# A change to a kernel

A Trainium2 kernel in raw Bass. Each change is traced through the code before it is run; then its result is given, and at the end why.

## The inputs

From the reference program:

~~~python
kernel_name = 'mk_lm_tower_d1_tok_ids2048_r4_e46c6d'
~~~

The reference program's inputs, by name, type and shape:

~~~text
x: int32 [16, 256]
L0_tok_emb_table: float32 [128, 512]
L0_tok_norm_weight: float32 [512]
L0_tok_proj_weight: float32 [512, 512]
L0_attn_Wq: float32 [512, 512]
L0_attn_Wk: float32 [512, 512]
L0_attn_Wv: float32 [512, 512]
L0_attn_Wo: float32 [512, 512]
L0_attn_gamma: float32 [32]
L0_attn_beta: float32 [32]
L0_ffn_SU_ug: float32 [512]
L0_ffn_SU_dp: float32 [2048]
L0_ffn_Wscale_ug: float32 [4096]
L0_ffn_Wscale_dp: float32 [512]
L0_ffn_W_up: float32 [2048, 512]
L0_ffn_W_gate: float32 [2048, 512]
L0_ffn_W_down: float32 [512, 2048]
~~~

## The kernel

This version passes the check below. Parts that the changes do not touch are left out, as marked.

~~~python
from contextlib import ExitStack
import concourse.bass as bass
from concourse import mybir
ALU = mybir.AluOpType
ACT = mybir.ActivationFunctionType
AX = mybir.AxisListType
F32 = mybir.dt.float32
F16 = mybir.dt.float16
I32 = mybir.dt.int32
U32 = mybir.dt.uint32
P = 128
SLOTS = 32
# ... lines 13 to 25 left out
DOWN_SQUARES = (4, 3, 3, 2, 2, 2)
# ... lines 27 to 30 left out
HADA_BESIDE = (11, 12, 13, 14, 15, 16, 16, 17, 17, 18, 18, 19, 19, 20, 21, 22)
DOWN_ORDER = (3, 2, 0, 1)
SUMS_AT = (4, 8, 12, 15)
ROWS_AT = (17, 19, 21, 23)
WO_AT = (18, 20, 22, 24)
X_LOW_AT = (20, 22, 24, 26)
X_MIX_AT = (23, 25, 27, 29)
FETCH_AT = {0: ((1, 0), (1, 1)), 1: ((1, 2), (1, 3)), 3: ((2, 0), (2, 1)), 4: ((2, 2), (2, 3)),
            7: ((3, 0), (3, 1)), 8: ((3, 2), (3, 3))}
NEXT_AT = (12, 14, 18, 25)
HEADS_AT0 = (4, 8, 12, 16)
O_AT0 = (5, 9, 13, 16)
O_FLIP_AT0 = (6, 10, 14, 17)
# ... lines 44 to 50 stand in the diff
B11, B21, B22, T1, T2, T3, T4 = range(7)
def units_before(s):
    return [UNIT_AT.index(s)] if s in UNIT_AT else []
def units_beside(s):
    return [TURNED + 2 * s, TURNED + 2 * s + 1] if s < UNITS_BESIDE else []
def down_squares(s):
    first = sum(DOWN_SQUARES[:s])
    return range(first, first + DOWN_SQUARES[s]) if s < len(DOWN_SQUARES) else ()
def down_splits(s):
    return [v for v in range(16) if SPLIT_BESIDE[v] == s]
def down_hadas(s):
    return [v for v in range(16) if HADA_BESIDE[v] == s]
def fetched(n, q, m):
    if q == 0:
        return 0, 4 * (n - 2) + m
    return 1 + m, 3 * (n - 2) + q - 1
def by_matmul(n):
    return isinstance(n, int) and n < 2
def later(n, slots):
# ... lines 70 to 75 stand in the diff
    return isinstance(n, int) and n == 0
def tower(nc, x, emb, norm_w, proj_w, wq, wk, wv, wo, gamma, beta, su_ug, su_dp, wsc_ug, wsc_dp,
          w_up, w_gate, w_down, c_square, c_half, c_column, out):
    VOCAB, D = emb.shape
    BATCH, SEQ = x.shape
    DH = gamma.shape[0]
    H = D // DH
    INTER = w_up.shape[0]
    DC = D // P
    FT = INTER // P
    T = 512
    NB = BATCH * SEQ // T
    QUADS = H // 4
# ... lines 89 to 92 left out
    assert VOCAB == P and SEQ == 256 and D == 512 and DH == 32 and FT == 16 and T == 2 * SEQ
# ... lines 94 to 101 left out
    with ctx:
# ... lines 103 to 107 left out
        att_tables = [nc.dram_tensor(f"att_table{q}", [VOCAB, 8 * P], F16, kind="Internal").ap() for q in range(QUADS)]
        products = nc.dram_tensor("products", [FT, P, 2 * 7 * 2 * P], F16, kind="Internal").ap()
        products_in = products.rearrange("f p (l c) -> p f l c", l=2)
# ... lines 111 to 113 left out
        val = sb("val", [P, 2, H, DH + 1], F16)
# ... lines 115 to 125 left out
        oT = sb("oT", [P, QUADS, 2, T], F16)
# ... lines 127 to 142 left out
        wide = sb("wide", [P, D])
# ... lines 144 to 180 left out
        nw_col, gamma_col, beta_col = cnt[:, 192:196], cnt[:, 196:197], cnt[0:DH, 197:198]
        prm, nw_rows = wide[0:52, 0:128], wide[64:68, 0:128]
# ... lines 183 to 185 left out
        beta_rows = late[0:DH, 0:512]
# ... lines 187 to 189 left out
        held = [wg[:, o:o + 3584].rearrange("p (l q k f) -> p l q k f", l=2, q=7, k=2) for o in HELD_AT]
# ... lines 191 to 211 left out
        banks = [ctx.enter_context(nc.psum_tensor(f"bank{i}", [P, 512], F32)) for i in range(8)]
# ... lines 213 to 216 left out
        HEADS = [banks[6 + i][:, 0:8 * (DH + 1)].rearrange("p (i d) -> p i d", d=DH + 1) for i in range(2)]
        WIDE_HEADS = [banks[4 + m][:, 0:8 * (DH + 1)].rearrange("p (j l d) -> p j l d", j=4, l=2) for m in range(4)]
# ... lines 219 to 230 left out
        ids_land idc_land hrow_land stored
# ... lines 232 to 236 left out
        gu_ss gu_rn gu_pow gu_scaled turned st_diag st_scaled st_hi st_lo st_low turn_land0 turn_land1 turn_land2
# ... lines 238 to 241 left out
        heads_ready den_done rden_done vl_copied o_summed o_done oh_done ol_done o_flipped oT_done
        wo_ready h1_done bn_done mv_done ve_done rstd_done xs_done xa_done xm_done xh_done xl_done
        flip_ready xc_done xhada_ready xThi_done xT_done
        direct_stored sums_stored chain_ready p3_ready seen corner_done xt_done
        gate_ready up_ready silu_done a_done ah_done al_done y_ready y_done y_last_done""".split()
        S = {n: sem(n) for n in names}
# ... lines 248 to 277 left out
        def p_pair(n, h):
            if by_matmul(n):
                return p16_odd if first(n) and h // 4 % 2 else p16
            return PB[h // 4 % 2]
        def feeding(b, f):
            return FT * b + (f - 2 * FT)
# ... lines 284 to 290 left out
        def staged_low(f):
            return UNITS - TURNED + f + 1
# ... lines 293 to 299 left out
        def _(sp):
# ... lines 301 to 307 left out
            def gu_load(n):
                w, g = (w_up if n % 2 else w_gate), n // 2
                rows_of_tile = w[512 * g:512 * g + 512, :].rearrange("(i p) d -> p i d", p=P)
                nc.sync.dma_start(raw[n], rows_of_tile).then_inc(S[f"gu_land{n}"], 16)
# ... lines 312 to 325 left out
            sp.wait_ge(S["qk_ready"], 1)
            down_load(0)
            sp.wait_ge(S["qk_ready"], 2)
            down_load(1)
            def load_ids_rows(n):
                sp.wait_ge(S["c_land"], 16)
                sp.wait_ge(S["onehotT_ready"], n)
                nc.sync.dma_start(ids_b[:, :], x_rows[n:n + 1, :].broadcast_to([P, T])).then_inc(S["ids_land"], 16)
            def store_tables():
                sp.wait_ge(S["a_lo"], 4)
                for q in range(QUADS):
                    nc.sync.dma_start(att_tables[q].rearrange("t (l h v) -> t l h v", l=2, v=P),
                                      att[:, :, 4 * q:4 * q + 4, :]).then_inc(S["tab_stored"], 16)
            def load_gather_ids(n):
                sp.wait_ge(S["c_land"], 16)
                nc.sync.dma_start(ids_p[:, :], x_cols[n, :, :]).then_inc(S["idp_land"], 16)
            def p_turn(n, q, m):
                way, g = fetched(n, q, m)
                sp.wait_ge(S[f"pg_land{way}"], 16 * g + 16)
                if n == 2 and q == 0 and m == 0:
                    sp.wait_ge(S["tab_stored"], 64)
                    sp.wait_ge(S["picked"], 2 * H)
                if n == 2 and q == 1 and m == 0:
                    sp.wait_ge(S["heads_ready"], 2 * QUADS)
                elif m == 0 and (n, q) != (2, 0):
                    sp.wait_ge(S["heads_ready"], QUADS * n + q - 1)
                nc.sync.dma_start_transpose(PB[q % 2][:, :, :, m * P:(m + 1) * P].rearrange("p l j t -> p (l j) t"),
                                            stages[way]).then_inc(S[f"pt_land{way}"], 16)
            def load_ids_columns(n):
                sp.wait_ge(S["c_land"], 16)
                sp.wait_ge(S["hrow_land"], 64 * n)
                nc.sync.dma_start(ids_c[:, :], x_cols[n, :, :]).then_inc(S["idc_land"], 16)
            def unit_turn(x):
                if x < UNITS:
                    sp.wait_ge(S["st_low"], x - TURNED + 1)
                else:
                    sp.wait_ge(S["st_lo"], x - UNITS + TURNED + 1)
                nc.sync.dma_start_transpose(unit_home(x), stage_of(x).rearrange("p l d -> p (l d)"))\
                    .then_inc(turning(x), 16)
            def o_turn(n, q):
                if q == 0:
                    sp.wait_ge(S["wo_ready"], 4 * n)
                sp.wait_ge(S["ol_done"], QUADS * n + q + 1)
                nc.sync.dma_start_transpose(oT[:, q, :, :].rearrange("p l (m t) -> p (l m) t", t=P),
                                            o16.rearrange("p l d -> p (l d)")).then_inc(S["oT_land"], 16)
            def x_turn(n, m):
                sp.wait_ge(S["xl_done"], 4 * n + m + 1)
                sp.wait_ge(S["xhada_ready"], 4 * n + m)
                nc.sync.dma_start_transpose(xn16.rearrange("p (k t) -> p k t", t=P),
                                            x16.rearrange("p l d -> p (l d)")).then_inc(S["xn_land"], 16)
            def store(b, m):
                sp.wait_ge(S["c_land"], 16)
                if m < 3:
                    sp.wait_ge(S["y_done"], 3 * b + m + 1)
# ... lines 380 to 385 stand in the diff
            def first_block():
                for s in range(SUMS_AT[3] + 1):
                    for x in units_beside(s) + [UNITS + v for v in down_splits(s)]:
                        unit_turn(x)
                    if s in (13, 15):
                        p_turn(2, 0, (s - 13) // 2)
                    if s - 1 in SUMS_AT:
                        o_turn(1, SUMS_AT.index(s - 1))
                last_unit_turns(16)
                o_turn(1, 3)
                last_unit_turns(17)
                p_turn(2, 0, 2)
                for m in range(4):
                    x_turn(1, m)
                p_turn(2, 0, 3)
                load_ids_columns(2)
                for m in range(4):
                    store(0, m)
            def block_io(b, n):
                for q in range(QUADS):
# ... lines 406 to 416 stand in the diff
                for m in range(4):
# ... lines 418 to 426 stand in the diff
            load_gather_ids(2)
# ... lines 428 to 433 stand in the diff
            sp.wait_ge(S["h_stored"], 16)
        @block.gpsimd
        def _(pool):
            steps = [0]
            def link(ins):
                steps[0] += 1
                ins.then_inc(S["pool_step"], 1)
                pool.wait_ge(S["pool_step"], steps[0])
            link(nc.gpsimd.memset(mhalf[:, :], -0.5))
            link(nc.gpsimd.memset(centre, 0.0))
            for j in range(4):
                r = slice(DH * j, DH * j + DH)
                last = nc.gpsimd.memset(centre[r, DH * j:DH * j + DH], -1.0 / DH)
# ... lines 447 to 476 left out
            def unit_low(x):
                pool.wait_ge(S["st_hi"], x + 1)
                nc.gpsimd.tensor_tensor(stage_of(x)[:, 1, :], unit_raw(x), stage_of(x)[:, 0, :], ALU.subtract)\
                    .then_inc(S["st_low"], 1)
# ... lines 481 to 496 left out
                if not (n == 2 and (q == 1 or q == 0 and m == 0)):
                    pool.wait_ge(S[f"pt_land{way}"], 16 * g)
                nc.gpsimd.indirect_dma_start(stages[way], None, att_tables[q],
                                             bass.IndirectOffsetOnAxis(ids_p[:, m:m + 1].bitcast(U32), axis=0))\
                    .then_inc(S[f"pg_land{way}"], 16)
            def fetch(n, s):
                for q, m in FETCH_AT.get(s, ()) if n > 1 else ():
                    gather(n, q, m)
                if s in NEXT_AT and n < NB - 1:
                    gather(n + 1, 0, NEXT_AT.index(s))
            def head_low(n, q):
                pool.wait_ge(S["oh_done"], QUADS * n + q + 1)
# ... lines 509 to 515 stand in the diff
                    m = ROWS_AT.index(s)
                    pool.wait_ge(S["h_stored"], 16)
                    pool.wait_ge(S["oT_land"], 16 * QUADS * n)
                    pool.wait_ge(S["h1_done"], 4 * n + m)
                    nc.gpsimd.indirect_dma_start(h_row[:, :], None, h_table,
                                                 bass.IndirectOffsetOnAxis(ids_c[:, m:m + 1].bitcast(U32), axis=0))\
                        .then_inc(S["hrow_land"], 16)
                if s in wo_at:
                    m = wo_at.index(s)
                    pool.wait_ge(S["ve_done"], 4 * n + m + 1)
                    power(rstd[:, m:m + 1], ve[:, m:m + 1]).then_inc(S["rstd_done"], 1)
            def feed(b, s):
                if s < FT:
# ... lines 529 to 532 left out
            def prep_low(f):
                _, sums, halves_of = prep_home(f)
                pool.wait_ge(S["st_hi"], staged(f))
                nc.gpsimd.tensor_tensor(halves_of[:, 1, :], sums, halves_of[:, 0, :], ALU.subtract).then_inc(S["st_low"], 1)
# ... lines 537 to 539 left out
            for s in range(SLOTS0):
# ... lines 541 to 546 left out
                if s in FIRST_ROWS_AT:
                    first_row(FIRST_ROWS_AT.index(s))
# ... lines 549 to 560 left out
            for s in range(SLOTS):
                fetch(1, s)
                if s - 1 in SUMS_AT:
                    head_low(1, SUMS_AT.index(s - 1))
# ... lines 565 to 578 left out
            for b in range(2, NB - 1):
# ... lines 580 to 585 left out
            for s in range(1, SLOTS):
                feed(NB - 1, s - 1)
        @block.vector
        def _(dve):
# ... lines 590 to 685 left out
            def ids(n):
                if by_matmul(n):
# ... lines 688 to 698 left out
                if by_matmul(n):
                    dve.wait_ge(S["heads_ready"], QUADS * n)
                for c in range(4):
                    last = nc.vector.tensor_scalar((onehot0 if by_matmul(n) else onehot)[:, c, :], iota_row, ids_f[:, c:c + 1], None, ALU.is_equal)
# ... lines 703 to 707 left out
            nc.vector.memset(val[:, 0, :, DH:DH + 1], 1.0)
            nc.vector.memset(val[:, 1, :, DH:DH + 1], 0.0).then_inc(S["v_lo"], 1)
            dve.wait_ge(S["gb_land"], 32)
            dve.wait_ge(S["blk_set"], 1)
            blocks_of = gamma_all.rearrange("p (a j) -> p a j", j=DH)
            gamma_of = gb[:, 0:DH].rearrange("p (a j) -> p a j", a=1).broadcast_to([P, 4, DH])
            link(nc.vector.tensor_tensor(blocks_of, ident.rearrange("p (a j) -> p a j", j=DH), gamma_of, ALU.mult))
            link(nc.vector.reduce_sum(gamma_col, gamma_all, AX.X))
            link(nc.vector.tensor_tensor(gamma_all[0:DH, 0:DH], ident[0:DH, 0:DH], gb[0:DH, DH:2 * DH], ALU.mult))
            link(nc.vector.reduce_sum(beta_col, gamma_all[0:DH, 0:DH], AX.X))
            link(nc.vector.tensor_tensor(centre, centre, ident, ALU.add))
            nc.vector.tensor_scalar(gamma_centre, centre, gamma_col, None, ALU.mult).then_inc(S["gm_ready"], 1)
            nc.vector.tensor_scalar(beta_rows.rearrange("p (h j) -> p h j", j=DH),
                                    centre[0:DH, 0:DH].rearrange("p (a j) -> p a j", a=1).broadcast_to([DH, H, DH]),
# ... lines 722 to 747 left out
            def heads(v, n=H):
                return v.rearrange("p (h d) -> p h d", d=DH)
            def per_head(v):
                return v.rearrange("p (h a) -> p h a", a=1).broadcast_to([P, H, DH])
            def features(i):
# ... lines 753 to 755 left out
                nc.vector.tensor_scalar(var, var, 1.0 / DH, 1e-5, ALU.mult, ALU.add).then_inc(S["pow_asked"], 1)
# ... lines 757 to 776 left out
            def val_low():
                dve.wait_ge(S["v_hi"], 1)
                nc.vector.scalar_tensor_tensor(val[:, 1, :, 0:DH], heads(QKV[2][:, :]), V_TOP, val[:, 0, :, 0:DH],
# ... lines 780 to 799 left out
            def product(n, s):
                if s < H:
                    i = H * n + s
                    if by_matmul(n):
# ... lines 804 to 826 left out
            def wide_head_rows(n, q):
                i = QUADS * n + q
                dve.wait_ge(S["vl_copied"], i - 2 * QUADS + 1)
                for m in range(4):
                    z = WIDE_HEADS[m][:, :, 0, DH:DH + 1].rearrange("p h a -> p (h a)")
# ... lines 832 to 835 left out
                for m in range(4):
                    part = wide[:, 128 * m:128 * m + 128].rearrange("p (j d) -> p j d", d=DH)
                    last = nc.vector.tensor_tensor(part, WIDE_HEADS[m][:, :, 0, 0:DH], part, ALU.add)
                last.then_inc(S["o_summed"], 1)
                dve.wait_ge(S["rden_done"], i + 1)
                dve.wait_ge(S["o_summed"], i - 2 * QUADS + 1)
                rows_of_heads = wide[:, :].rearrange("p (i d) -> p i d", d=DH)
                nc.vector.tensor_tensor(rows_of_heads, rows_of_heads,
                                        zr[:, :, :].rearrange("p m (h a) -> p (m h) a", a=1).broadcast_to([P, 16, DH]),
                                        ALU.mult).then_inc(S["o_done"], 1)
            def head_rows(n, q):
                if not by_matmul(n):
                    wide_head_rows(n, q)
                    return
                i = QUADS * n + q
                dve.wait_ge(S["heads_ready"], i + 1)
                for k in range(2):
                    z = HEADS[k][:, :, DH:DH + 1].rearrange("p (m h) a -> p m (h a)", m=2)
                    last = nc.vector.tensor_tensor(zr[:, 2 * k:2 * k + 2, :], z,
                                                   eps_col.rearrange("p (m a) -> p m a", a=1).broadcast_to([P, 2, 4]),
                                                   ALU.add)
                last.then_inc(S["den_done"], 1)
                dve.wait_ge(S["den_done"], i + 1)
                nc.vector.reciprocal(zr[:, :, :], zr[:, :, :]).then_inc(S["rden_done"], 1)
                dve.wait_ge(S["rden_done"], i + 1)
                dve.wait_ge(S["ol_done"], i)
                for k in range(2):
                    last = nc.vector.tensor_tensor(
                        wide[:, 256 * k:256 * k + 256].rearrange("p (i d) -> p i d", d=DH), HEADS[k][:, :, 0:DH],
                        zr[:, 2 * k:2 * k + 2, :].rearrange("p m (h a) -> p (m h) a", a=1).broadcast_to([P, 8, DH]),
                        ALU.mult)
                last.then_inc(S["o_done"], 1)
            def x_low(n, m):
                dve.wait_ge(S["xh_done"], 4 * n + m + 1)
                nc.vector.scalar_tensor_tensor(x16[:, 1, :], wide[:, :], rstd[:, m:m + 1], x16[:, 0, :],
                                               ALU.mult, ALU.subtract).then_inc(S["xl_done"], 1)
# ... lines 872 to 899 left out
            def prep(f):
# ... lines 901 to 904 left out
                if f == 3:
                    dve.wait_ge(S["direct_stored"], 512)
                if f:
                    dve.wait_ge(S["st_scaled"], staged_low(f - 1))
# ... lines 909 to 914 left out
                if f:
                    dve.wait_ge(S["st_low"], staged_low(f - 1))
# ... lines 917 to 919 left out
                nc.vector.tensor_tensor(s4, a12, s2, ALU.subtract).then_inc(S["st_scaled"], 1)
            def diagonal(b, f):
                dve.wait_ge(S["chain_ready"], chain(b, f, 3))
                dve.wait_ge(S["seen"], chain(b, f, 3))
                nc.vector.tensor_tensor(corners[f % 2].rearrange("p (a c) -> p a c", a=4)[:, 0:4:3, :],
                                        seen13[f % 2].rearrange("p (a c) -> p a c", a=2),
                                        PAIR[f % 2][:, :].rearrange("p (a c) -> p a c", a=2), ALU.add).then_inc(S["corner_done"], 1)
            def upper(b, f):
                dve.wait_ge(S["p3_ready"], feeding(b, f) + 1)
                nc.vector.tensor_tensor(corners[f % 2][:, 256:512], seen2[f % 2], PAIR[f % 2][:, 256:512], ALU.add)\
                    .then_inc(S["corner_done"], 1)
            def gated(b, f):
                dve.wait_ge(S["silu_done"], FT * b + f + 1)
                dve.wait_ge(S["seen"], chain(b, f, 4))
                dve.wait_ge(S["corner_done"], 2 * FT * b + (2 * f - 4 * FT + 1))
# ... lines 935 to 937 left out
            def row_of(n, m):
                return h1[:, n % 2, m, :] if isinstance(n, int) else h1[:, bass.ds(n % 2, 1), m, :].rearrange("p a d -> p (a d)")
            def row_sum(n, m):
                i = 4 * n + m
                dve.wait_ge(S["wo_ready"], i + 1)
                dve.wait_ge(S["hrow_land"], 64 if first(n) else 16 * (i + 1))
                row = row_of(n, m)
                if isinstance(n, int) and n == 1 and m < RING:
                    dve.wait_ge(*landed(UNITS + 13 + m))
                if isinstance(n, int) and n == 1 and m == RING:
                    dve.wait_ge(S["bound_done"], 1)
                nc.vector.scalar_tensor_tensor(row, WOUT[m % 2][:, :], k_o, row if first(n) else h_row[:, :], ALU.mult, ALU.add)\
# ... lines 950 to 953 left out
            def row_norm(n, m):
                i = 4 * n + m
                row = row_of(n, m)
                dve.wait_ge(S["par_land"], PARAMS)
                dve.wait_ge(S["bn_done"], i + 1)
                nc.vector.bn_aggr(mv[:, :], bn[:, :]).then_inc(S["mv_done"], 1)
                dve.wait_ge(S["mv_done"], i + 1)
                nc.vector.tensor_scalar(ve[:, m:m + 1], mv[:, 1:2], 1e-5, None, ALU.add).then_inc(S["ve_done"], 1)
                dve.wait_ge(S["xl_done"], i)
                dve.wait_ge(S["ol_done"], QUADS * n + QUADS)
                nc.vector.scalar_tensor_tensor(wide[:, :], row, mv[:, 0:1], su_b[:, :], ALU.subtract, ALU.mult)\
                    .then_inc(S["xs_done"], 1)
                dve.wait_ge(S["xs_done"], i + 1)
                butterfly(halves(x_mid, P), halves(wide[:, :], P)).then_inc(S["xa_done"], 1)
# ... lines 968 to 975 stand in the diff
                if s in mix_at:
                    (xT_low if by_matmul(n) else x_low_corner)(n, mix_at.index(s))
                if s in wo_at:
                    row_sum(n, wo_at.index(s))
                    row_norm(n, wo_at.index(s))
            def attend_first(s):
                if s in O_AT0:
                    head_rows(0, O_AT0.index(s))
            def tail():
                for m in range(4):
                    row_sum(0, m)
                    if m:
# ... lines 988 to 1009 left out
            def finish(b, m):
                i = 4 * b + m
                dve.wait_ge(S["y_ready"], i + 1)
                if m:
                    dve.wait_ge(S["stored"], 16 * i)
# ... lines 1015 to 1020 left out
            for s in range(SLOTS0):
# ... lines 1022 to 1029 left out
                if s - 1 in WO_UNIT_AT:
                    wo_low(WO_UNIT_AT.index(s - 1))
# ... lines 1032 to 1050 left out
            for s in range(SLOTS):
# ... lines 1052 to 1057 left out
                if s - 1 in SUMS_AT:
                    head_rows(1, SUMS_AT.index(s - 1))
# ... lines 1060 to 1086 left out
                if s == 0:
                    ids(2)
                else:
                    product(2, s)
                feed(1, s, UP[s % 2])
                if s == 0:
                    product(2, s)
                if s in (20, 24, 28):
                    finish(1, (s - 20) // 4)
                attend(2, s)
                for f in preps(s):
                    prep(f)
            finish(1, 3)
# ... lines 1100 to 1111 stand in the diff
            with dve.Fori(2, NB - 1) as b:
                for s in range(SLOTS):
                    corner_slot(b, s, True)
                    if s == 0:
                        product(b + 1, s)
                    if s in (20, 24, 28):
                        finish(b, (s - 20) // 4)
                    attend(b + 1, s)
                finish(b, 3)
            for s in range(SLOTS):
                corner_slot(NB - 1, s, False)
            for m in range(4):
                finish(NB - 1, m)
        @block.scalar
        def _(act):
            squares = {}
            def square_sum(dst, src, name, unused=sg[:, :], **kw):
                if squares:
                    act.wait_ge(S[squares["last"]], squares[squares["last"]])
                squares[name] = squares.get(name, 0) + 1
# ... lines 1132 to 1134 left out
            def copy(dst, src, **kw):
                return nc.scalar.activation(dst, src, ACT.Copy, **kw)
            def gu_square(n, i):
                if i == 0:
                    act.wait_ge(S[f"gu_land{n}"], 16)
# ... lines 1140 to 1151 left out
            def unit_high(x):
                if x < TURNED:
                    n, i = unit_place(x)
                    act.wait_ge(S["turned"], x + 1)
                    copy(wgu[:, n, i, 0, :, :].rearrange("p k f -> p (k f)"), TURN[x % 3][:, :]).then_inc(S["st_hi"], 1)
# ... lines 1157 to 1161 left out
                if x < UNITS:
                    act.wait_ge(S["gu_scaled"], x // 8 + 1)
                    copy(unit_raw(x), unit_raw(x), scale=unit_scale(x)).then_inc(S["st_scaled"], 1)
                    act.wait_ge(S["st_scaled"], x - TURNED + 1)
                    copy(stage_of(x)[:, 0, :], unit_raw(x)).then_inc(S["st_hi"], 1)
                else:
                    act.wait_ge(S["d_mix"], 4 * min(x - UNITS, 3) + 4)
                    act.wait_ge(S["split_scaled"], 1)
                    copy(stage_of(x)[:, 0, :], unit_raw(x), scale=unit_scale(x)).then_inc(S["st_hi"], 1)
            nc.scalar.dma_start(nw_rows, in_rows(norm_w)).then_inc(S["nw_land"], 16)
            nc.scalar.dma_start(gb[:, 0:DH], rows(gamma, DH)).then_inc(S["gb_land"], 16)
            nc.scalar.dma_start(gb[:, DH:2 * DH], rows(beta, DH)).then_inc(S["gb_land"], 16)
# ... lines 1174 to 1178 left out
            def small_copy(u):
                act.wait_ge(S["t_ready"], u + 1)
                copy(small_t[u // 4][:, u % 4, :], TURN_SMALL[u][:, :]).then_inc(S["t_copied"], 1)
# ... lines 1182 to 1191 left out
            copy(xTf, VT[:, :]).then_inc(S["vt_copied"], 1)
# ... lines 1193 to 1205 left out
            def qk_copy(i):
                act.wait_ge(S["qk_turned"], i + 1)
                copy(qkT[:, 512 * i:512 * i + 512], QK_TURN[i][:, :]).then_inc(S["qk_copied"], 1)
# ... lines 1209 to 1217 left out
            copy(cnt[:, :], COUNT0[:, :]).then_inc(S["count_copied"], 1)
# ... lines 1219 to 1223 left out
            for j in range(4):
# ... lines 1225 to 1227 left out
                copy(att_v[:, 0, j, :, :], sq[:, j, :].rearrange("p (q v) -> p q v", v=P), scale=32.0).then_inc(S["a_hi"], 1)
            def val_high():
                act.wait_ge(S["v_ready"], 1)
                copy(val[:, 0, :, 0:DH], QKV[2][:, :].rearrange("p (h d) -> p h d", d=DH), scale=V_TOP).then_inc(S["v_hi"], 1)
            def wo_high(k):
                if k == 0:
                    act.wait_ge(S["wo_scale"], 4)
                act.wait_ge(S["t_ready"], 17 + k)
                copy(wo_t[:, 0, k, :], TURN[(TURNED + k) % 3][:, :], scale=vn[:, k:k + 1]).then_inc(S["wo_hi"], 1)
            def product(n, s):
                if s == 0 and not first(n):
                    act.wait_ge(S["count_ready"], n + 1)
                    act.wait_ge(S["p_done"], H * n)
                    copy(cnt[:, :], COUNT[:, :]).then_inc(S["count_copied"], 1)
                if s < H:
                    i = H * n + s
                    act.wait_ge(S["p_done"], i + 1)
                    if s % 4 == 0 and isinstance(n, int) and n == 1:
                        act.wait_ge(S["heads_ready"], QUADS * n + s // 4)
# ... lines 1247 to 1264 stand in the diff
            def xT_high(n, m):
                act.wait_ge(S["xhada_ready"], 4 * n + m + 1)
                if m == 0:
                    act.wait_ge(S["up_ready"], FT * n)
                copy(xT[:, 0, :, m * P:(m + 1) * P], PICK[1][:, :].rearrange("p (k t) -> p k t", t=P))\
                    .then_inc(S["xThi_done"], 1)
            def x_high_corner(n, m):
                i, c = 4 * n + m, slice((m % 2) * P, (m % 2) * P + P)
                mixed = PICK[1][:, :].rearrange("p (q k t) -> p q k t", q=2, k=2)
                act.wait_ge(S["xhada_ready"], i + 1)
                if m == 0 and isinstance(n, int):
                    act.wait_ge(S["up_ready"], FT * n)
                    act.wait_ge(S["sums_stored"], 160)
                elif m == 0:
                    act.wait_ge(S["p3_ready"], feeding(n, 0))
                if m < 2:
                    copy(x_corner[:, 0:2, 0, :, c], mixed)
                    copy(x_kept[m], PICK[1][:, :]).then_inc(S["xThi_done"], 1)
                    return
                copy(x_corner[:, B22, 0, :, c], mixed[:, 1, :, :]).then_inc(S["xThi_done"], 1)
                act.wait_ge(S["xt_done"], 6 * n + 3 * (m - 2) - 9)
                copy(x_sums[:, :, 0, :, c], x_t.rearrange("p (q k t) -> p q k t", q=4, k=2)).then_inc(S["xThi_done"], 1)
            def x_high(n, m):
                act.wait_ge(S["xm_done"], 4 * n + m + 1)
                act.wait_ge(S["rstd_done"], 4 * n + m + 1)
                if first(n):
                    act.wait_ge(S["flip_ready"], m)
                elif not (isinstance(n, int) and m == 0):
                    act.wait_ge(S["xn_land"], 16 * (4 * (n - 1) + m))
                copy(x16[:, 0, :], wide[:, :], scale=rstd[:, m:m + 1]).then_inc(S["xh_done"], 1)
            def attend(n, s):
# ... lines 1296 to 1303 stand in the diff
                if s in O_AT0:
                    head_high(0, O_AT0.index(s))
                if s in O_FLIP_AT0:
                    q = O_FLIP_AT0.index(s)
                    act.wait_ge(S["o_flipped"], q + 1)
                    copy(oT[:, q, :, :], banks[6][:, :].bitcast(F16).rearrange("p (l t) -> p l t", l=2))\
                        .then_inc(S["oT_done"], 1)
            def x_copied(m):
                act.wait_ge(S["flip_ready"], m + 1)
                act.wait_ge(S["xhada_ready"], m)
                copy(xn16, PICK[0][:, :].bitcast(F16)).then_inc(S["xc_done"], 1)
            def tail():
                for m in range(4):
# ... lines 1317 to 1325 left out
            def down_unit(v):
# ... lines 1327 to 1330 left out
                copy(wd[:, DOWN_ORDER[v % 4], v // 4, 0, :, :].rearrange("p f d -> p (f d)"), D_HADA[v][:, :],
# ... lines 1332 to 1336 left out
                    nc.scalar.activation(sg[:, :], bank[:, :], ACT.Silu, scale=sc[:, s:s + 1]).then_inc(S["silu_done"], 1)
            def direct_store(f):
                for up in range(2):
                    quarters_of = wgu[:, 2 * (f // 4) + up, f % 4, :, 2 * up:4, :].rearrange("p l k f -> p l (k f)")
                    home = products_in[:, f, :, 512:768] if up else products_in[:, f, :, 0:512]
                    nc.scalar.dma_start(home, quarters_of).then_inc(S["direct_stored"], 16)
            def prep_high(f):
                _, sums, halves_of = prep_home(f)
                act.wait_ge(S["st_scaled"], staged_low(f))
                if f:
                    act.wait_ge(S["sums_stored"], 16 * f)
                copy(halves_of[:, 0, :], sums).then_inc(S["st_hi"], 1)
# ... lines 1349 to 1380 stand in the diff
                    see(corners[s % 2][:, 512:768], b, s, 4)
            def corner_high(b, s):
                if 0 < s <= FT:
                    f = s - 1
                    if f == FT - 4 and not (isinstance(b, int) and b == NB - 1):
                        for way in range(1, 5):
                            act.wait_ge(S[f"pt_land{way}"], 48 * b)
                    act.wait_ge(S["a_done"], FT * b + f + 1)
                    copy(hid[:, 0, f, :], a_pair[f % 2]).then_inc(S["ah_done"], 1)
            def feed_high(b, s):
                if s < FT:
                    if s == FT - 4 and not (isinstance(b, int) and b in (0, NB - 1)):
# ... lines 1393 to 1395 left out
                    copy(hid[:, 0, s, :], a32[:, :]).then_inc(S["ah_done"], 1)
            for s in range(SLOTS0):
# ... lines 1398 to 1402 left out
                if s in WO_UNIT_AT:
                    wo_high(WO_UNIT_AT.index(s))
# ... lines 1405 to 1408 left out
                if s in WO_SQUARES_AT:
                    act.wait_ge(S["w_land3"], 16)
                    rt = WO_SQUARES_AT.index(s)
# ... lines 1412 to 1414 left out
            for s in range(SLOTS):
# ... lines 1416 to 1420 left out
                if s - 1 in SUMS_AT:
                    head_high(1, SUMS_AT.index(s - 1))
# ... lines 1423 to 1431 left out
            act.wait_ge(S["y_ready"], 4)
            act.wait_ge(S["stored"], 64)
            for s in range(SLOTS):
                if s:
                    product(2, s)
                feed(1, s, GATE[s % 2])
                feed_high(1, s)
                if s == 0:
                    product(2, s)
                attend(2, s)
                for f in range(4 * s, min(4 * s + 4, FT)):
                    direct_store(f)
                for f in preps(s - 2):
# ... lines 1445 to 1452 stand in the diff
                    product(b + 1, s)
                    corner_high(b, s)
                    attend(b + 1, s)
            for s in range(SLOTS):
                corner_slot(NB - 1, s, False)
                corner_high(NB - 1, s)
        @block.tensor
        def _(pe):
            mm = nc.tensor.matmul
            def turn(bank, pieces, rights, done):
                for i in range(4):
                    if rights is None:
# ... lines 1465 to 1468 left out
            def split_mm(dst, w, v, first, final, **kw):
                mm(dst, w[0], v[0], start=first, stop=False, **kw)
# ... lines 1471 to 1490 left out
            def down_hada(v):
                if v and (HADA_BESIDE[v] < FT or v % 2 == 0 and HADA_BESIDE[v - 2] < FT):
                    pe.wait_ge(S["d_lo"], v)
                elif v > 1:
# ... lines 1495 to 1519 left out
            def beta_part(i):
                mm(QKV[i][:, :], ones[0:DH, :], beta_rows, start=True, stop=False)
# ... lines 1522 to 1553 left out
            def count(n, bank):
                for i in range(2):
                    c = SEQ * i
                    tokens = onehot0 if by_matmul(n) else onehot
# ... lines 1558 to 1579 left out
            for j in range(4):
                r = slice(DH * j, DH * j + DH)
                for q in range(QUADS):
# ... lines 1583 to 1590 left out
            def picks(n, s):
                if s == 0 and not first(n):
# ... lines 1593 to 1595 left out
                for h in () if not by_matmul(n) else (0, 1) if s == 0 else (s + 1,) if s + 1 < H else ():
# ... lines 1597 to 1599 left out
                    if first(n) and h < 4:
                        pe.wait_ge(S["a_lo"], h + 1)
                    if h < 2 and not first(n):
# ... lines 1603 to 1607 left out
            def sums(n, s):
                heads_at, wo_at, mix_at = (HEADS_AT0, (), ()) if first(n) else (SUMS_AT, later(n, WO_AT), later(n, X_MIX_AT))
                if s in heads_at:
                    q = heads_at.index(s)
                    pe.wait_ge(S["pl_done"], H * n + 4 * q + 4)
                    if first(n):
                        pe.wait_ge(S["oT_done"], q)
                    if not (first(n) and q == 0):
                        pe.wait_ge(S["o_done"], QUADS * n + q)
                    if q == 0:
                        pe.wait_ge(S["count_copied"], n + 1)
                    if first(n) and q == 0:
# ... lines 1620 to 1622 left out
                    for m in range(4) if not by_matmul(n) else ():
                        for j in range(4):
                            both = val[:, :, 4 * q + j, :]
                            mm(WIDE_HEADS[m][:, j, :, :], weights[:, 0, j, m * P:(m + 1) * P], both, start=j == 0, stop=False,
                               skip_group_check=True)
                            last = mm(WIDE_HEADS[m][:, j, 0, :], weights[:, 1, j, m * P:(m + 1) * P], both[:, 0, :],
                                      start=False, stop=j == 3, skip_group_check=True)
                    for m in range(4) if by_matmul(n) else ():
# ... lines 1631 to 1636 left out
                    last.then_inc(S["heads_ready"], 1)
                if first(n) and s in O_FLIP_AT0:
                    q = O_FLIP_AT0.index(s)
                    pe.wait_ge(S["ol_done"], QUADS * n + q + 1)
# ... lines 1641 to 1646 left out
                if s in mix_at:
                    x_mix(n, mix_at.index(s))
                if s in wo_at:
                    wo_rows(n, wo_at.index(s))
# ... lines 1651 to 1653 left out
            def x_flip(m):
                pe.wait_ge(S["xl_done"], m + 1)
# ... lines 1656 to 1662 left out
            def x_mix(n, m):
                if first(n):
# ... lines 1665 to 1668 left out
                if first(n) and m == 0:
# ... lines 1670 to 1674 left out
            def wo_rows(n, m):
                if m == 0 and first(n):
                    pe.wait_ge(S["oT_done"], QUADS)
                    pe.wait_ge(S["wo_lo"], 4)
                elif m == 0:
                    pe.wait_ge(S["oT_land"], 16 * QUADS * n)
# ... lines 1681 to 1703 left out
            def quarter_product(dst, f, w, x, begin, final):
                for k in range(2):
                    last = split_mm(dst, [held[f % HELD][:, l, w, k, :] for l in range(2)], [XQ[x][:, l, k, :] for l in range(2)],
                                    begin and k == 0, final and k == 1, skip_group_check=not begin)
                return last
            def p1(b, f):
                j = feeding(b, f)
# ... lines 1711 to 1715 left out
                pe.wait_ge(S[f"gu_land{f % HELD}"], 16 * (uses(f % HELD) * (b - 2) + f // HELD + 2))
# ... lines 1717 to 1719 left out
            def p2(b, f):
                j = feeding(b, f)
# ... lines 1722 to 1725 left out
                if j >= 2:
                    pe.wait_ge(S["corner_done"], 2 * j - 2)
                quarter_product(PAIR[f % 2][:, 0:256], f, A12, B21, True, True)
            def corner_products(b, f):
                j = feeding(b, f)
# ... lines 1731 to 1745 left out
                pe.wait_ge(S["corner_done"], 2 * j + 1)
# ... lines 1747 to 1754 left out
            def feed_down(b, s):
                m, part = (s - FT) // 4, (s - FT) % 4
                if b >= 2 and part == 0:
                    pe.wait_ge(*((S["seen"], chain(b, FT - 2 + m, 4)) if m < 2 else (S["corner_done"], 2 * feeding(b, FT - 4 + m) + 2)))
# ... lines 1759 to 1774 left out
            def feed(b, s):
                if s < FT and b >= 2:
                    corner_products(b, s)
                elif s < FT:
# ... lines 1779 to 1792 left out
            for s in range(SLOTS0):
# ... lines 1794 to 1798 left out
                if s in WO_UNIT_AT:
                    wo_turn(WO_UNIT_AT.index(s))
# ... lines 1801 to 1804 left out
            for s in range(SLOTS):
                now = down_hadas(s)
                if s < FT:
# ... lines 1808 to 1819 left out
                    if s == FIT_BESIDE + 1:
                        pe.wait_ge(S["o_done"], QUADS + 1)
# ... lines 1822 to 1830 left out
                if s == SUMS_AT[0]:
                    pe.wait_ge(S["bound_low"], 2)
                if s == SUMS_AT[1]:
                    pe.wait_ge(S["bound_low"], 3)
                attend(1, s)
            for b in range(1, NB - 1):
# ... lines 1837 to 1839 left out
            for s in range(SLOTS):
                feed(NB - 1, s)
# ... lines 1842 to 1873 left out
~~~

## The check

Each version is built for the chip and then run in the instruction-level simulator with its race detector on. The run must end, and the outputs must be finite and agree with the reference within bounds. A version can fail by a data race, a semaphore race, a deadlock, NaN or inf, wrong values, a read of memory that it has not written, or a refusal by the build. The simulator fills memory that was never written with NaN and refuses most reads of bytes that still belong to an earlier tile. The race detector takes semaphore waits and drains, with what follows from them, as order. Queue order serves between TensorE's matmuls and transposes, except in the row-tile case below; on another engine it does not order a compute instruction's write after an earlier compute instruction's read, whatever the distance. It also counts as data races, when nothing orders them, two engines on one PSUM bank and 32-partition quadrant, reads included; two matmuls from different row tiles of one tiling mode into one bank and quadrant; and two Pool instructions in which different Q7 cores both read or both write the same 16 partitions, the cores being counted from each operand's start partition. A wait on an engine's compute instruction covers its earlier compute instructions. Most reads of SBUF or PSUM bytes last written under another tensor's name are refused, padding included.

## Change 1, to the kernel above

~~~diff
--- before.py
+++ after.py
@@ -44,7 +44,10 @@
 FIRST_ROWS_AT = (6, 8, 9, 11)
 SLOTS0 = 18
 PREP_AT = (0, 2, 4, 5, 7, 8, 10, 11, 13, 14, 16, 18, 20, 22, 24, 26)
-FIRST_LOADS_AT = {21: (0,), 23: (3,), 28: (4, 5), 30: (1, 2)}
+HEADS_SEEN_AT = (5, 9, 13, 16)
+HEADS_HIGH_AT = (6, 10, 14, 16)
+LOADS_BESIDE = ((6, 7, 8, 9), (10, 11, 12, 13), (14, 15), (4, 5, 0))
+LAST_LOADS = (1, 2, 3)
 HELD = 6
 HELD_AT = (18432, 11264, 14848, 22016, 25600, 29184)
 A11, A12, A22, S1, S2, S3, S4 = range(7)
@@ -70,6 +73,10 @@
     return slots if by_matmul(n) else tuple(s + 1 for s in slots)
 def preps(s):
     return [f for f in range(16) if PREP_AT[f] == s]
+def seen_at(n):
+    return SUMS_AT if isinstance(n, int) and n < 3 else HEADS_SEEN_AT
+def high_at(n):
+    return SUMS_AT if isinstance(n, int) and n < 3 else HEADS_HIGH_AT
 def uses(r):
     return 3 if r < 4 else 2
 def first(n):
@@ -380,6 +387,17 @@
                 else:
                     sp.wait_ge(S["y_last_done"], b + 1)
                 nc.sync.dma_start(out_rows[b, m, :, :], o_out[m][:, :]).then_inc(S["stored"], 16)
+            def first_load(r):
+                sp.wait_ge(S["direct_stored"], 512)
+                sp.wait_ge(S["st_scaled"], staged_low({0: 11, 3: 12}.get(r, 15)))
+                sp.wait_ge(S["sums_stored"], 256 if r in (1, 2) else 16 * r + 16)
+                if r in (1, 2):
+                    sp.wait_ge(S["st_low"], staged_low(15))
+                nc.sync.dma_start(held[r].rearrange("p l q k f -> p (l q k f)"), products[r, :, :]).then_inc(S[f"gu_land{r}"], 16)
+            def held_load(b, f):
+                r, left = f % HELD, f - HELD if f >= HELD else max(g for g in range(FT) if g % HELD == f)
+                sp.wait_ge(S["corner_done"], 2 * feeding(b, left) + 2)
+                nc.sync.dma_start(held[r].rearrange("p l q k f -> p (l q k f)"), products[f, :, :]).then_inc(S[f"gu_land{r}"], 16)
             def last_unit_turns(s):
                 for v in down_splits(s):
                     unit_turn(UNITS + v)
@@ -406,11 +424,23 @@
                     for m in range(4):
                         if q < 3:
                             p_turn(n, q + 1, m)
-                        elif n < NB - 1 and m < 2:
+                        elif n < NB - 1 and m < 2 and b == 1:
                             p_turn(n + 1, 0, m)
                     if q == 2 and n < NB - 1:
                         load_gather_ids(n + 1)
+                    if b > 1 and q == 0:
+                        for f in LOADS_BESIDE[0]:
+                            held_load(b, f)
+                    if b > 1 and q == 2 and n < NB - 1:
+                        for m in range(2):
+                            p_turn(n + 1, 0, m)
                     o_turn(n, q)
+                    if b > 1 and q < 3:
+                        for f in LOADS_BESIDE[q + 1]:
+                            held_load(b, f)
+                if b > 1:
+                    for f in LAST_LOADS:
+                        held_load(b, f)
                 if n < NB - 1:
                     p_turn(n + 1, 0, 2)
                 x_turn(n, 0)
@@ -418,9 +448,17 @@
                     if m == 3 and n < NB - 1:
                         p_turn(n + 1, 0, 3)
                         load_ids_columns(n + 1)
+                    if b == 1 and m == 3:
+                        for r in (4, 5, 1, 2):
+                            first_load(r)
                     store(b, m)
+                    if b == 1 and m < 2:
+                        first_load((0, 3)[m])
                     if m < 3:
                         x_turn(n, m + 1)
+            def last_loads():
+                for f in range(HELD, FT):
+                    held_load(NB - 1, f)
             load_ids_rows(1)
             store_tables()
             load_ids_columns(1)
@@ -428,6 +466,7 @@
             first_block()
             for b in range(1, NB - 1):
                 block_io(b, b + 1)
+            last_loads()
             for m in range(4):
                 store(NB - 1, m)
             sp.wait_ge(S["stored"], 16 * 4 * NB)
@@ -509,7 +548,7 @@
                 nc.gpsimd.tensor_tensor(o16[:, 1, :], wide[:, :], o16[:, 0, :], ALU.subtract)\
                     .then_inc(S["ol_done"], 1)
             def attend(n, s):
-                sums_at, wo_at = (O_AT0, ()) if first(n) else (SUMS_AT, later(n, WO_AT))
+                sums_at, wo_at = (O_AT0, ()) if first(n) else (high_at(n), later(n, WO_AT))
                 if s in sums_at and n != 1:
                     head_low(n, sums_at.index(s))
                 if s in ROWS_AT and not first(n):
@@ -968,8 +1007,8 @@
                 dve.wait_ge(S["xa_done"], i + 1)
                 butterfly(halves(wide[:, :], 2 * P), halves(x_mid, 2 * P)).then_inc(S["xm_done"], 1)
             def attend(n, s):
-                if s in SUMS_AT and not by_matmul(n):
-                    head_rows(n, SUMS_AT.index(s))
+                if s in seen_at(n) and not by_matmul(n):
+                    head_rows(n, seen_at(n).index(s))
                 low_at, mix_at, wo_at = later(n, X_LOW_AT), later(n, X_MIX_AT), later(n, WO_AT)
                 if s in low_at:
                     x_low(n, low_at.index(s))
@@ -1100,12 +1139,15 @@
             def corner_slot(b, s, attending):
                 if 0 < s <= FT:
                     upper(b, s - 1)
+                corner_first = s in HEADS_HIGH_AT and s < FT
+                if corner_first:
+                    diagonal(b, s)
                 if attending:
                     if s == 0:
                         ids(b + 1)
                     else:
                         product(b + 1, s)
-                if s < FT:
+                if s < FT and not corner_first:
                     diagonal(b, s)
                 if 0 < s <= FT:
                     gated(b, s - 1)
@@ -1247,18 +1289,19 @@
                     if s % 4 == 0 and s >= 8 and first(n):
                         act.wait_ge(S["heads_ready"], s // 4 - 1)
                     copy(p_pair(n, s)[:, 0, s % 4, :], prod[:, s % 2, :]).then_inc(S["ph_done"], 1)
+            def head_seen(n, q):
+                act.wait_ge(S["heads_ready"], QUADS * n + q + 1)
+                act.wait_ge(S["ol_done"], QUADS * n + q)
+                if q == 0:
+                    act.wait_ge(S["xl_done"], 4 * n)
+                for m in range(4):
+                    last = copy(wide[:, 128 * m:128 * m + 128].rearrange("p (j d) -> p j d", d=DH),
+                                WIDE_HEADS[m][:, :, 1, 0:DH])
+                last.then_inc(S["vl_copied"], 1)
             def head_high(n, q):
-                if not by_matmul(n):
-                    act.wait_ge(S["heads_ready"], QUADS * n + q + 1)
-                    act.wait_ge(S["ol_done"], QUADS * n + q)
-                    if q == 0:
-                        act.wait_ge(S["xl_done"], 4 * n)
-                        act.wait_ge(S["stored"], 64 * n - 64)
-                    for m in range(4):
-                        last = copy(wide[:, 128 * m:128 * m + 128].rearrange("p (j d) -> p j d", d=DH),
-                                    WIDE_HEADS[m][:, :, 1, 0:DH])
-                    last.then_inc(S["vl_copied"], 1)
                 act.wait_ge(S["o_done"], QUADS * n + q + 1)
+                if not by_matmul(n) and q == 0:
+                    act.wait_ge(S["stored"], 64 * n - 64)
                 if not first(n) and not (isinstance(n, int) and q == 0):
                     act.wait_ge(S["oT_land"], 16 * (QUADS * (n - 1) + q))
                 copy(o16[:, 0, :], wide[:, :]).then_inc(S["oh_done"], 1)
@@ -1296,8 +1339,11 @@
                 wo_at, mix_at = later(n, WO_AT), later(n, X_MIX_AT)
                 if s - 1 in wo_at:
                     x_high(n, wo_at.index(s - 1))
-                if s in SUMS_AT and not by_matmul(n):
-                    head_high(n, SUMS_AT.index(s))
+                if not by_matmul(n):
+                    if s in SUMS_AT and high_at(n) is SUMS_AT:
+                        head_seen(n, SUMS_AT.index(s))
+                    if s in high_at(n):
+                        head_high(n, high_at(n).index(s))
                 if s in mix_at:
                     (xT_high if by_matmul(n) else x_high_corner)(n, mix_at.index(s))
             def attend_first(s):
@@ -1349,32 +1395,22 @@
             def prep_store(f):
                 act.wait_ge(S["st_low"], staged_low(f))
                 nc.scalar.dma_start(products_in[:, f, :, 768:1792], prep_home(f)[2]).then_inc(S["sums_stored"], 16)
-            def held_load(r, f):
-                nc.scalar.dma_start(held[r].rearrange("p l q k f -> p (l q k f)"), products[f, :, :]).then_inc(S[f"gu_land{r}"], 16)
-            def first_load(r):
-                if r == 0:
-                    act.wait_ge(S["direct_stored"], 512)
-                act.wait_ge(S["st_scaled"], staged_low({0: 11, 3: 12}.get(r, 15)))
-                if r == 1:
-                    act.wait_ge(S["sums_stored"], 256)
-                held_load(r, r)
             def see(dst, b, f, number):
                 act.wait_ge(S["chain_ready"], chain(b, f, number))
                 copy(dst, CHAIN[f % 2][:, 0:256]).then_inc(S["seen"], 1)
-            def corner_slot(b, s, loading):
+            def corner_slot(b, s, attending):
                 if s == 0:
                     see(seen13[0][:, 0:256], b, 0, 1)
                 if s < FT:
                     see(seen2[s % 2], b, s, 2)
+                if attending and s in HEADS_SEEN_AT:
+                    head_seen(b + 1, HEADS_SEEN_AT.index(s))
+                if s < FT:
                     see(seen13[s % 2][:, 256:512], b, s, 3)
                 if 0 < s <= FT:
                     f = s - 1
                     act.wait_ge(S["corner_done"], 2 * FT * b + (2 * f - 4 * FT + 2))
                     nc.scalar.activation(sg[:, :], corners[f % 2][:, 0:512], ACT.Silu, scale=sc[:, f:f + 1]).then_inc(S["silu_done"], 1)
-                    if f + HELD < FT:
-                        held_load(f % HELD, f + HELD)
-                    elif loading:
-                        held_load(f % HELD, f % HELD)
                 if s + 1 < FT:
                     see(seen13[(s + 1) % 2][:, 0:256], b, s + 1, 1)
                 if s < FT:
@@ -1445,8 +1481,6 @@
                     prep_store(f)
                 for f in preps(s - 1):
                     prep_high(f)
-                for r in FIRST_LOADS_AT.get(s, ()):
-                    first_load(r)
             with act.Fori(2, NB - 1) as b:
                 for s in range(SLOTS):
                     corner_slot(b, s, True)
~~~

### Trace

1. Hunks in order.
 - Constants: `HEADS_SEEN_AT`, `HEADS_HIGH_AT`, `LOADS_BESIDE`, `LAST_LOADS` replace `FIRST_LOADS_AT`.
 - `seen_at`/`high_at` give `SUMS_AT` for integer n < 3, else the new slots.
 - SP gains `first_load` and `held_load` (semaphores `gu_land0..5`; buffers `held[r]`, `products`). `block_io` interleaves them and moves `p_turn(n+1,0,0..1)` to q == 2; `last_loads` is added.
 - Pool: `head_low` follows `high_at`. DVE: `head_rows` follows `seen_at`, and `diagonal` precedes `product` at slots 6, 10, 14.
 - Act: `head_high` splits into `head_seen` (WIDE_HEADS to `wide`) and `head_high` (`wide` to `o16`); the `stored` wait goes to the second. All held loads leave Act.

2. Load counts. `gu_load` brings each `gu_land{r}` to 16. `p1` wants `16 * (uses(r)*(b-2) + f//HELD + 2)`. At b=2 this is f=0: 32, f=6: 48, f=12: 64; at b=3, f=0: 80. SP issues `first_load` for 0,3,4,5,1,2, then per middle block f=6..15, 4,5,0,1,2,3, which is 16 loads: three each for r<4 and two each for r=4,5. The last block loads 6..15. All counts match `uses`.

3. Is `held[r]` free when reloaded? `left` is f-6, or 12,13,14,15,10,11 for f=0..5. SP waits `corner_done` at `2 * feeding(b, left) + 2`. DVE order is diagonal(0)=1, upper(0)=2, diagonal(1)=3, upper(1)=4; the `corner_first` slots still run upper(s-1) before diagonal(s). The wait therefore means upper(left) is done, and that waited for `p3_ready`. The old Act load also sat behind `see(..., 4)`, a wait that goes away here. Does p3 follow chain product 4 on PE? That body is left out. `x_high_corner` takes `p3_ready` as leave to overwrite `x_corner`, and PE waits `corner_done` 2j+1 near the end of `corner_products`, so p3 appears to be the last product. A wait on it covers earlier PE work.

4. Two loads on one `gu_land`: load f+12 waits until upper(f+6) is done, which PE reaches only after `p1(f+6)` waited for the preceding full 16. The increments cannot mix.

5. `first_load` data. It waits for `direct_stored` 512 = 16 f × 2 × 16. `sums_stored` 16r+16 gives 16, 64, 80, 96 for r=0,3,4,5, and 256 for 1,2. `prep_high(f)` waits for 16*f, so these DMAs land one after another and a cumulative count names rows truthfully. Later products rows 6..15 are covered, since SP has waited for 256 before any `held_load`. PE's block-1 weight reads: `store(1,0)` comes first on SP and waits `y_done` 4, behind PE's down products. Those follow the feeds.

6. Does SP block itself in block 1? `first_load(0)` needs prep(11) at DVE slot 18, after `finish(1,0)` at slot 20. `first_load(3)` needs prep(12), slot 20, behind `store(1,1)`, slot 24. Loads 4,5,1,2 need prep(15) at slot 26 and its store at Act slot 28; `x_turn(2,3)` was already issued. Act slot 28 needs nothing that SP holds back. No cycle here.

7. Middle block, say b=2, n=3. SP issues p_turn(3,1,m), then loads 6..9 (upper(0..3), DVE slots 1..4), then `o_turn(3,0)` on `ol_done` 13 (Pool slot 6). Act slot 6 writes `o16` after `o_done` from DVE slot 5. Loads 10..13 follow, waiting upper(4..7). The last is DVE slot 8.

8. Suspicion: DVE `product(b+1, 8)` needs p_turn(3,2,m), which now stands behind upper(7). In `corner_slot`, `upper(b, s - 1)` precedes `product`, so upper(7) runs first at slot 8. At slot 7 the product is head 7, served by q=1. Pool's gathers for q=3 at slots 7, 8 wait for the same turn; DVE can reach upper(7) with only Pool work of earlier slots. Pool's feed placement is partly left out. This closes with little room.

9. Next, `o_turn(3,1)` needs Pool slot 10. Act's `head_high(3,1)` needs `oT_land` for o_turn(3,0), already issued. Loads 14,15 need upper(8), upper(9), at slots 9 and 10. Then p_turn(3,3,m) serves DVE slot 12 and Act's `pt_land >= 48*b` at slot 13. PE's f=10..13 were loaded earlier.

10. Moved `p_turn(n+1,0,0)`: `heads_ready` is 4n+3, sums q=2 at PE slot 12, the last reader of that PB[0]. Its gather is Pool slot 12, after `load_gather_ids`. `p_turn(n+1,0,1)` needs Pool slot 14. Does anything up to slot 14 need `o_turn(n,2)`? Act waits for it only in `head_high(n,3)`, slot 16. Pool's `head_low(n,2)` at 14 needs only o_turn(n,1). Loads 14,15 are already out. Closed.

11. Loads 4,5,0 wait upper(10..12); 1,2,3 wait upper(13..15), slot 16 at latest. `last_loads` follows `store(NB-2,3)`, which depends on the previous DVE block's end, and PE has six resident features meanwhile.

12. `head_seen` at Act slot 5 sits between see 2 and see 3. It needs `heads_ready` from PE slot 4, before PE's feed(5). For q=3, sums run at PE slot 15 and the read is at slot 16. DVE `head_rows` waits `vl_copied`. PE's next sums waits `o_done`: slot 8 needs DVE slot 5, slot 12 slot 9, slot 15 slot 13. `wo_rows` is the first other heavy PE user printed, and it waits all of `oT_land` for n.

13. Moved wait `stored >= 64*n - 64`. `head_seen` now writes `wide` without it. `wide` keeps `xl_done` and `ol_done`. The question is whether any `o_out[m]` lies in `wide`; that definition is left out. `finish` m=0, 1 at slots 20, 24 coincides with `row_norm` and `x_low` using `wide`, so those cannot lie there. `o16` is the same size, and the wait still precedes its write. `o_out[2]` and `o_out[3]` remain unproved.

14. Operands: plain DMAs on SP from DRAM to SBUF have the earlier shapes; Act copies are unchanged. Pool and Act agree on slots, since Pool's n is at least 3 where Act's is a register.

15. Weighing: no printed line yields a cycle, a wrong count or an open overwrite. The riskiest new access is `head_seen` writing `wide` before the `stored` wait, closed for m<2 by the slot overlap. Next is `held_load` without chain 4, closed by `p3_ready` in `upper`. The forecast is a pass, with a data race as the main alternative.

Verdict before the run: it passes the check (chance of passing: 76 in 100).

### Result

The version passed the check. It also gave the right result on a Trainium2 chip.

## Why change 1 passed

A near version deadlocked:

~~~text
DeadlockException: Deadlock detected!
simulate(): machine quiescent with 5 timeline(s) still parked — deadlock:
  Core 0: SP waits for PL, PL waits for SP.
  The program has branches, so an instruction said to be still to come may never run.
  Core 0: SP is stuck at I-361 (DmaTransposeAnt, kernel.py:376): ol_done (Sem221) is 14 and must be >= 15. PL I-1503 (TensorTensor, kernel.py:545) would add 1, but comes 4 instructions after I-1496, where PL is stuck; 17 more instructions would add to it.
[cut]
~~~

From that version to this one:

~~~diff
--- before.py
+++ after.py
@@ -425,5 +425,5 @@
                         if q < 3:
                             p_turn(n, q + 1, m)
-                        elif n < NB - 1 and m < 2:
+                        elif n < NB - 1 and m < 2 and b == 1:
                             p_turn(n + 1, 0, m)
                     if q == 2 and n < NB - 1:
@@ -432,4 +432,7 @@
                         for f in LOADS_BESIDE[0]:
                             held_load(b, f)
+                    if b > 1 and q == 2 and n < NB - 1:
+                        for m in range(2):
+                            p_turn(n + 1, 0, m)
                     o_turn(n, q)
                     if b > 1 and q < 3:
~~~

The risky place is quad 2 of a middle block. `HEADS_HIGH_AT` moves Pool's `head_low(n, 2)` to slot 14, and `NEXT_AT` also puts `gather(n + 1, 0, 1)` there. That gather waits `pt_land0` >= 16 * g. For n = 3 it is gather(4, 0, 1), with g = 9 and a target of 144, which only the landing of `p_turn(4, 0, 0)` completes.

In the near version SP issued that turn in the q == 3 pass, behind `o_turn(3, 2)`, which waits `ol_done` >= 4*3 + 2 + 1 = 15. The message says exactly this: `ol_done` is 14, and the Pool TensorTensor that would add 1 comes 4 instructions after I-1496, where Pool is stuck. I-1496 is likely the gather's wait; the message does not name it, and the slot order of fetch and attend is left out.

Here `if b > 1 and q == 2 and n < NB - 1:` puts both turns before `o_turn(n, q)`. `p_turn(4, 0, 0)` needs `heads_ready` 15, from PE slot 12, and the slot-12 gather. Neither needs `o_turn(3, 2)`, so the ring is open. With b == 1 the old place serves: n = 2 keeps `SUMS_AT`, so `head_low(2, 2)` stands at slot 12.

The deciding rule comes from the code: waits on in-order instruction streams must not form a cycle.

The trace in hindsight. Step 10 decided it. It asked whether anything up to slot 14 needs `o_turn(n,2)` and found nothing. It did not quote the gather's `pt_land` wait, which makes the moved turn necessary, and step 15 ranked `head_seen` as the riskiest access instead. The load counts hold on recount: 16 loads per middle block, three for r < 4 and two for r = 4, 5, and `heads_ready` 4n+3.

Steps 3, 8 and 13 rested partly on left-out lines: the end of `corner_products`, Pool's feed placement, and the home of `o_out`. For this run the pass settles that no race or cycle arose there. The correct chip result fits, without proving each order.

To carry over. When a change moves a handshake step to a later slot on one queue, check what already stands in that slot, here a gather waiting on a transpose, and whether the issuing queue sends that transpose before it waits for the moved step.
